# A change to a kernel

A Trainium2 kernel in Tile for eight cores. Each change is traced through the code before it is run; then its result is given, and at the end why.

## The reference

~~~python
import numpy as np
import jax
import jax.numpy as jnp
def _softmax(x, axis=-1):
    return jax.nn.softmax(x, axis=axis)
def _gelu(x):
    return jax.nn.gelu(x, approximate=True)
def _silu(x):
    return jax.nn.silu(x)
def _sigmoid(x):
    return jax.nn.sigmoid(x)
def _layernorm(x, axis=-1, eps=1e-05):
    m = jnp.mean(x, axis=axis, keepdims=True)
    v = jnp.var(x, axis=axis, keepdims=True)
    return (x - m) / jnp.sqrt(v + eps)
def _scatter_add(tgt, idx, src, axis=0):
    return tgt.at[idx].add(src)
def _segment_sum(src, seg, n):
    return jax.ops.segment_sum(src, seg, n)
kernel_name = 'mk_seq_preln_d1_jaxref_r4_2909f6'
def setup_float32(seed: int=0):
    np.random.seed(seed)
    _w = jnp.asarray
    def _L0_attn_setup():
        import jax, jax.numpy as jnp
        import numpy as np
        B, S, D, H = (2, 512, 256, 16)
        HD = D // H
        key = jax.random.key(0)
        k0, k1, k2 = jax.random.split(key, 3)
        return {'x': jax.random.normal(k0, (B, S, D), jnp.float32), 'qkv_w': jax.random.normal(k1, (D, 3 * D), jnp.float32) / np.sqrt(D).astype(np.float32), 'qkv_b': jnp.zeros((3 * D,), jnp.float32), 'out_w': jax.random.normal(k2, (D, D), jnp.float32) / np.sqrt(D).astype(np.float32), 'out_b': jnp.zeros((D,), jnp.float32)}
    _L0_attn_in = _L0_attn_setup()
    def _L0_ffn_setup():
        import jax, jax.numpy as jnp
        import numpy as np
        B, L, D = (2, 256, 256)
        HID, E, K = (512, 8, 2)
        key = jax.random.key(0)
        ks = jax.random.split(key, 4)
        std = 0.02
        return {'x': jax.random.normal(ks[0], (B, L, D), dtype=jnp.float32), 'router_scale': jnp.ones((D,), dtype=jnp.float32), 'router_w': jax.random.normal(ks[1], (D, E), dtype=jnp.float32) * std, 'gating_w': jax.random.normal(ks[2], (E, 2, HID, D), dtype=jnp.float32) * std, 'linear_w': jax.random.normal(ks[3], (E, HID, D), dtype=jnp.float32) * std, 'per_expert_scale': jnp.ones((E,), dtype=jnp.float32)}
    _L0_ffn_in = _L0_ffn_setup()
    _d = {'L0_attn_x': _L0_attn_in['x'], 'L0_attn_qkv_w': _L0_attn_in['qkv_w'], 'L0_attn_qkv_b': _L0_attn_in['qkv_b'], 'L0_attn_out_w': _L0_attn_in['out_w'], 'L0_attn_out_b': _L0_attn_in['out_b'], 'L0_ffn_router_scale': _L0_ffn_in['router_scale'], 'L0_ffn_router_w': _L0_ffn_in['router_w'], 'L0_ffn_gating_w': _L0_ffn_in['gating_w'], 'L0_ffn_linear_w': _L0_ffn_in['linear_w'], 'L0_ffn_per_expert_scale': _L0_ffn_in['per_expert_scale']}
    _x0 = _d['L0_attn_x']
    _d['L0_attn_x'] = jax.random.normal(jax.random.fold_in(jax.random.key(0), 1), (8, 1024, 256), dtype=_x0.dtype)
    del _x0
    return _d
def reference_float32(L0_attn_x, L0_attn_qkv_w, L0_attn_qkv_b, L0_attn_out_w, L0_attn_out_b, L0_ffn_router_scale, L0_ffn_router_w, L0_ffn_gating_w, L0_ffn_linear_w, L0_ffn_per_expert_scale):
    def _L0_attn_ref(x, qkv_w, qkv_b, out_w, out_b):
        import jax, jax.numpy as jnp
        import numpy as np
        B, S, D, H = (2, 512, 256, 16)
        HD = D // H
        b, s, d = x.shape
        h, hd = (H, d // H)
        scale = 1.0 / np.sqrt(hd).astype(np.float32)
        qkv = (x @ qkv_w + qkv_b).reshape(b, s, 3, h, hd)
        q, k, v = (qkv[:, :, 0], qkv[:, :, 1], qkv[:, :, 2])
        logits = jnp.einsum('bqhd,bkhd->bhqk', q, k)
        causal_mask = jnp.triu(jnp.ones((s, s), bool), 1)
        logits = jnp.where(causal_mask, -jnp.inf, logits) * scale
        att = jax.nn.softmax(logits, axis=-1)
        out = jnp.einsum('bhqk,bkhd->bqhd', att, v).reshape(b, s, d)
        return out @ out_w + out_b
    def _L0_ffn_ref(x, router_scale, router_w, gating_w, linear_w, per_expert_scale):
        import jax, jax.numpy as jnp
        import numpy as np
        B, L, D = (2, 256, 256)
        HID, E, K = (512, 8, 2)
        d = x.shape[-1]
        var = jnp.mean(jnp.square(x), axis=-1, keepdims=True)
        r_in = x * jax.lax.rsqrt(var + 1e-06)
        r_in = r_in * jax.lax.rsqrt(jnp.array(d, dtype=r_in.dtype)) * router_scale
        logits = jnp.dot(r_in, router_w).astype(jnp.float32)
        probs = jax.nn.softmax(logits, axis=-1)
        _, top_k_idx = jax.lax.top_k(logits, K)
        indicator = jax.nn.one_hot(top_k_idx, probs.shape[-1], dtype=probs.dtype)
        gate_weights = indicator.sum(axis=-2) * probs
        renorm = jnp.sum(gate_weights, axis=-1, keepdims=True)
        renorm = jnp.where(renorm > 0.0, renorm, 1.0)
        weights = probs / renorm
        top_k_w = jnp.take_along_axis(weights, top_k_idx, axis=-1)
        combine = jnp.einsum('blke,blk->ble', indicator, top_k_w)
        combine = combine * per_expert_scale
        gate0 = jnp.einsum('bld,ehd->bleh', x, gating_w[:, 0])
        gate1 = jnp.einsum('bld,ehd->bleh', x, gating_w[:, 1])
        act = jax.nn.gelu(gate0) * gate1
        out = jnp.einsum('bleh,ehd,ble->bld', act, linear_w, combine)
        return out.astype(x.dtype)
    x = L0_attn_x
    x = x + _L0_attn_ref(_layernorm(x, axis=-1), L0_attn_qkv_w, L0_attn_qkv_b, L0_attn_out_w, L0_attn_out_b)
    x = x + _L0_ffn_ref(_layernorm(x, axis=-1), L0_ffn_router_scale, L0_ffn_router_w, L0_ffn_gating_w, L0_ffn_linear_w, L0_ffn_per_expert_scale)
    return x
_drawn_inputs = setup_float32
def setup_float32(seed=0):
    import zlib
    import numpy as np
    out = dict(_drawn_inputs(seed))
    spreads = {'L0_attn_qkv_b': (0.0, 0.1),
     'L0_attn_out_b': (0.0, 0.1),
     'L0_ffn_router_scale': (1.0, 0.6),
     'L0_ffn_per_expert_scale': (1.0, 0.6)}
    factors = {'L0_ffn_router_w': 3.619, 'L0_ffn_gating_w': 3.128, 'L0_ffn_linear_w': 3.125}
    for name, (base, spread) in spreads.items():
        noise = np.random.default_rng([zlib.crc32(name.encode()), seed]).standard_normal(out[name].shape)
        drawn = base * np.exp(spread * noise) if base else spread * noise
        out[name] = jnp.asarray(drawn.astype(out[name].dtype))
    for name, factor in factors.items():
        out[name] = (out[name] * factor).astype(out[name].dtype)
    return out
def setup_inputs():
    return {k: jnp.asarray(v).astype(jnp.bfloat16) for k, v in setup_float32(0).items()}
def reference(**inputs):
    out = reference_float32(**{k: v.astype(jnp.float32) for k, v in inputs.items()})
    return jax.tree.map(lambda v: v.astype(jnp.bfloat16), out)
~~~

## The kernel

This version passes the check below.

~~~python
import concourse.bass as bass
import concourse.tile as tile
from concourse import mybir
BF = mybir.dt.bfloat16
HF = mybir.dt.float16
F32 = mybir.dt.float32
I32 = mybir.dt.int32
U32 = mybir.dt.uint32
ALU = mybir.AluOpType
ACT = mybir.ActivationFunctionType
ET = mybir.EngineType
NT = 1024
D = 256
H = 16
HD = 16
E = 8
HID = 512
CH = 256
NCH = NT // CH
C = 128
def input_shard_spec():
    return {"L0_attn_x": (("core_a", "core_b", "hbm"), None, None)}
def bcast(ap, n):
    return ap.unsqueeze(len(ap.shape)).to_broadcast(list(ap.shape) + [n])
class K:
    def __init__(self, tc, ins, outs):
        self.tc, self.nc, self.ins, self.outs = tc, tc.nc, ins, outs
    def run(self):
        tc = self.tc
        with (
            tc.sbuf_pool(name="const", bufs=1) as self.cp,
            tc.sbuf_pool(name="work", bufs=2) as self.wp,
            tc.psum_pool(name="ps", bufs=3) as self.ps,
            tc.psum_pool(name="pm", bufs=2) as self.pm,
        ):
            self.setup()
            self.load_x()
            self.load_w()
            for t in range(NCH):
                self.qkv(t)
            for t in range(NCH):
                self.attn(t)
                self.post(t)
                if t > 0:
                    self.moe(t - 1)
                    self.send(t - 1)
            self.moe(NCH - 1)
            self.send(NCH - 1)
    def t(self, pool, shape, dt, name, **kw):
        return pool.tile(shape, dt, name=name, tag=kw.pop("tag", name), **kw)
    def setup(self):
        nc, cp = self.nc, self.cp
        self.ident = self.t(cp, [128, 128], HF, "ident")
        nc.gpsimd.memset(self.ident[:], 1.0)
        nc.gpsimd.affine_select(out=self.ident[:], in_=self.ident[:], compare_op=ALU.is_equal, fill=0.0,
                                base=0, pattern=[[-1, 128]], channel_multiplier=1)
        self.ident32 = self.t(cp, [128, 128], F32, "ident32")
        nc.vector.tensor_copy(self.ident32[:], self.ident[:])
        self.tri = self.t(cp, [128, 128], BF, "tri")
        nc.gpsimd.memset(self.tri[:], 1.0)
        nc.gpsimd.affine_select(out=self.tri[:], in_=self.tri[:], compare_op=ALU.is_gt, fill=0.0,
                                base=0, pattern=[[1, 128]], channel_multiplier=-1)
        self.ones = self.t(cp, [128, 128], BF, "ones")
        nc.vector.memset(self.ones[:], 1.0)
        self.mhalf = self.t(cp, [128, 8], F32, "mhalf")
        nc.vector.memset(self.mhalf[:], -0.5)
        pid_i = self.t(cp, [128, 1], I32, "pid_i")
        nc.gpsimd.iota(pid_i[:], pattern=[[0, 1]], base=0, channel_multiplier=1)
        pid_b = self.t(cp, [128, 1], I32, "pid_b")
        nc.vector.tensor_scalar(pid_b[:], pid_i[:], 16, None, op0=ALU.bitwise_and)
        self.par = self.t(cp, [128, 2], F32, "par")
        nc.vector.tensor_scalar(self.par[:, 0:1], pid_b[:], 0, None, op0=ALU.is_equal)
        nc.vector.tensor_scalar(self.par[:, 1:2], pid_b[:], 16, None, op0=ALU.is_equal)
        io_i = self.t(cp, [128, 8], I32, "io_i")
        nc.gpsimd.iota(io_i[:], pattern=[[1, 8]], base=0, channel_multiplier=0)
        self.iota8 = self.t(cp, [128, 8], F32, "iota8")
        nc.vector.tensor_copy(self.iota8[:], io_i[:])
        self.ebase = self.t(cp, [128, 8], F32, "ebase")
        nc.vector.tensor_scalar(self.ebase[:], self.iota8[:], float(C), None, op0=ALU.mult)
    def load_x(self):
        nc, cp = self.nc, self.cp
        x = self.ins["L0_attn_x"]
        self.x = []
        for t in range(NCH):
            xt = self.t(cp, [128, 2, D], BF, f"x{t}")
            nc.sync.dma_start(out=xt[:], in_=x[0, t * CH:(t + 1) * CH, :].rearrange("(j p) d -> p j d", p=128))
            self.x.append(xt)
    def load_w(self):
        nc, cp, ins = self.nc, self.cp, self.ins
        self.wqkv = self.t(cp, [128, 2, 768], BF, "wqkv")
        nc.scalar.dma_start(out=self.wqkv[:], in_=ins["L0_attn_qkv_w"].rearrange("(k p) n -> p k n", p=128))
        qb = self.t(cp, [128, 6], BF, "qb")
        nc.scalar.dma_start(out=qb[:], in_=ins["L0_attn_qkv_b"].rearrange("(c p) -> p c", p=128), allow_slow_non_contiguous=True)
        self.qb = self.t(cp, [128, 6], F32, "qb32")
        nc.vector.tensor_copy(self.qb[:], qb[:])
        self.kbm = self.t(cp, [128, 2, 2], F32, "kbm")
        for p in range(2):
            for g in range(2):
                nc.vector.tensor_mul(self.kbm[:, p, g:g + 1], self.qb[:, 2 + g:3 + g], self.par[:, p:p + 1])
        self.wo = self.t(cp, [128, 2, D], BF, "wo")
        nc.scalar.dma_start(out=self.wo[:], in_=ins["L0_attn_out_w"].rearrange("(k p) n -> p k n", p=128))
        ob = self.t(cp, [1, D], BF, "ob")
        nc.scalar.dma_start(out=ob[:], in_=ins["L0_attn_out_b"][:].unsqueeze(0))
        vb = self.t(cp, [128, 2], BF, "vb")
        nc.vector.tensor_copy(vb[:], qb[:, 4:6])
        pb = self.t(self.pm, [1, 512], F32, "pb", tag="m")
        for k in range(2):
            nc.tensor.matmul(pb[:, 0:D], lhsT=vb[:, k:k + 1], rhs=self.wo[:, k, :], start=(k == 0), stop=(k == 1))
        ob32 = self.t(cp, [1, D], F32, "ob32")
        nc.vector.tensor_tensor(ob32[:], pb[:, 0:D], ob[:], op=ALU.add)
        self.obh = self.t(cp, [1, D], BF, "obh")
        self.obl = self.t(cp, [1, D], BF, "obl")
        nc.vector.tensor_copy(self.obh[:], ob32[:])
        nc.vector.tensor_tensor(self.obl[:], ob32[:], self.obh[:], op=ALU.subtract)
        rw = self.t(cp, [128, 2, E], BF, "rw")
        nc.scalar.dma_start(out=rw[:], in_=ins["L0_ffn_router_w"].rearrange("(k p) e -> p k e", p=128))
        rsc = self.t(cp, [128, 2], BF, "rsc")
        nc.scalar.dma_start(out=rsc[:], in_=ins["L0_ffn_router_scale"].rearrange("(k p) -> p k", p=128), allow_slow_non_contiguous=True)
        self.wr = self.t(cp, [128, 2, E], F32, "wr")
        for k in range(2):
            nc.vector.tensor_scalar(self.wr[:, k, :], rw[:, k, :], rsc[:, k:k + 1], 1.0 / 16.0, op0=ALU.mult, op1=ALU.mult)
        pes = self.t(cp, [1, E], BF, "pes")
        nc.scalar.dma_start(out=pes[:], in_=ins["L0_ffn_per_expert_scale"][:].unsqueeze(0))
        pp = self.t(self.pm, [128, 512], F32, "pp", tag="m")
        nc.tensor.matmul(pp[:, 0:E], lhsT=self.ones[0:1, :], rhs=pes[:], start=True, stop=True)
        self.pes = self.t(cp, [128, E], F32, "pes32")
        nc.vector.tensor_copy(self.pes[:], pp[:, 0:E])
        self.wg = [[None, None] for _ in range(E)]
        self.wl = []
        gw = ins["L0_ffn_gating_w"]
        for e in range(E):
            for g in range(2):
                w = self.t(cp, [128, 2, HID], BF, f"wg{e}_{g}")
                nc.sync.dma_start_transpose(out=w[:], in_=gw[e, g, :, :])
                self.wg[e][g] = w
        for e in range(E):
            w = self.t(cp, [128, 4, D], BF, f"wl{e}")
            nc.sync.dma_start(out=w[:], in_=ins["L0_ffn_linear_w"][e].rearrange("(m p) d -> p m d", p=128))
            self.wl.append(w)
        zero = self.t(cp, [128, 8 * D], HF, "zero")
        nc.gpsimd.memset(zero[:], 0.0)
        self.xg, self.yg = [], []
        for t in range(NCH):
            xg = nc.dram_tensor(f"xg{t}", [E * C, D], HF)
            yg = nc.dram_tensor(f"yg{t}", [E * C, D], BF)
            nc.sync.dma_start(out=xg[:, :].rearrange("(p j) d -> p (j d)", p=128), in_=zero[:])
            self.xg.append(xg)
            self.yg.append(yg)
        self.qT, self.kT, self.v = {}, {}, {}
        self.x2, self.slot, self.wt = {}, {}, {}
        self.sc = {}
    def ln(self, xin, n, name):
        nc, wp = self.nc, self.wp
        mv = self.t(wp, [128, n, 2], F32, name + "mv")
        for j in range(n):
            st = self.t(wp, [128, 6], F32, name + "st", bufs=4)
            nc.vector.bn_stats(st[:], xin(j))
            nc.vector.bn_aggr(mv[:, j, :], st[:])
        ve = self.t(wp, [128, n], F32, name + "ve")
        nc.gpsimd.tensor_scalar(ve[:], mv[:, :, 1], 1e-5, None, op0=ALU.add)
        rs = self.t(wp, [128, n], F32, name + "rs")
        nc.gpsimd.tensor_tensor(rs[:], ve[:], self.mhalf[:, 0:n], op=ALU.pow)
        return mv, rs
    def qkv(self, t):
        nc, wp, cp = self.nc, self.wp, self.cp
        xt = self.x[t]
        mv, rs = self.ln(lambda j: xt[:, j, :], 2, "a")
        h = self.t(wp, [128, 2, D], HF, "h")
        for j in range(2):
            nc.vector.tensor_scalar(h[:, j, :], xt[:, j, :], mv[:, j, 0:1], rs[:, j:j + 1], op0=ALU.subtract, op1=ALU.mult)
        pt = self.t(self.pm, [128, 2, 2, 128], HF, "pt", tag="m")
        for j in range(2):
            for k in range(2):
                nc.tensor.transpose(pt[:, k, j, :], h[:, j, k * 128:(k + 1) * 128], self.ident[:])
        hT = self.t(wp, [128, 2, CH], HF, "hT")
        nc.vector.tensor_copy(hT[:], pt[:].rearrange("p k j q -> p k (j q)"))
        qT = self.t(cp, [128, 2, CH], HF, f"qT{t}")
        kT = self.t(cp, [128, 2, 2, CH], HF, f"kT{t}")
        v = self.t(cp, [128, 2, H, HD + 1], HF, f"v{t}")
        nc.gpsimd.memset(v[:, :, :, HD:HD + 1], 1.0)
        pq = self.t(self.pm, [128, 2, CH], F32, "pq", tag="m")
        for g in range(2):
            for k in range(2):
                nc.tensor.matmul(pq[:, g, :], lhsT=self.wqkv[:, k, g * 128:(g + 1) * 128], rhs=hT[:, k, :], start=(k == 0), stop=(k == 1))
        for g in range(2):
            nc.scalar.activation(qT[:, g, :], pq[:, g, :], ACT.Identity, bias=self.qb[:, g:g + 1])
        pk = self.t(self.pm, [128, 2, CH], F32, "pk", tag="m")
        for g in range(2):
            for k in range(2):
                nc.tensor.matmul(pk[:, g, :], lhsT=self.wqkv[:, k, 256 + g * 128:256 + (g + 1) * 128], rhs=hT[:, k, :], start=(k == 0), stop=(k == 1))
        for g in range(2):
            for p in range(2):
                nc.vector.tensor_scalar(kT[:, p, g, :], pk[:, g, :], self.par[:, p:p + 1], self.kbm[:, p, g:g + 1], op0=ALU.mult, op1=ALU.add)
        pv = self.t(self.pm, [128, 2, D], F32, "pv", tag="m")
        for j in range(2):
            for k in range(2):
                nc.tensor.matmul(pv[:, j, :], lhsT=hT[:, k, j * 128:(j + 1) * 128], rhs=self.wqkv[:, k, 512:768], start=(k == 0), stop=(k == 1))
        nc.vector.tensor_copy(v[:, :, :, 0:HD], pv[:].rearrange("p j (h d) -> p j h d", h=H))
        self.qT[t], self.kT[t], self.v[t] = qT, kT, v
    def attn(self, t):
        nc, wp = self.nc, self.wp
        qT = self.qT[t]
        at = self.t(wp, [128, 2, D], HF, "at")
        for G in range(2):
            for par in range(2):
                P = {}
                for c in range(t + 1):
                    w = 512 if c < t else 384
                    for half in range(2):
                        s_ps = self.t(self.ps, [128, 2, 512], F32, "s", tag="s")
                        for s2 in range(2):
                            s = half * 2 + s2
                            r = slice(32 * s, 32 * s + 32)
                            nc.tensor.matmul(s_ps[:, s2, 0:256], lhsT=self.kT[c][r, par, G, 0:128], rhs=qT[r, G, :],
                                             start=True, stop=True, tile_position=(32 * s, 0))
                            lo = 0 if c < t else 128
                            nc.tensor.matmul(s_ps[:, s2, 256:256 + 256 - lo], lhsT=self.kT[c][r, par, G, 128:256], rhs=qT[r, G, lo:256],
                                             start=True, stop=True, tile_position=(32 * s, 0))
                        p_sb = self.t(wp, [128, 2, 512], HF, "p", bufs=12)
                        nc.scalar.activation(p_sb[:, :, 0:w], s_ps[:, :, 0:w], ACT.Exp, scale=0.25, bias=-2.0)
                        if c == t:
                            dv = p_sb[:].rearrange("p s (a b) -> p s a b", a=2)[:, :, :, 0:128]
                            nc.gpsimd.affine_select(out=dv, in_=dv, compare_op=ALU.is_ge, fill=0.0, base=0,
                                                    pattern=[[0, 2], [0, 2], [1, 128]], channel_multiplier=-1)
                        P[(c, half)] = p_sb
                acc = self.t(self.pm, [128, 2, 4, HD + 1], F32, "acc", tag="m")
                for s in range(4):
                    hh = 8 * G + 2 * s + par
                    for qb in range(2):
                        n = 2 * t + qb + 1
                        for kb in range(n):
                            c, j = kb // 2, kb % 2
                            if c < t:
                                off = j * 256 + qb * 128
                            else:
                                off = (qb * 128) if j == 0 else 256
                            nc.tensor.matmul(acc[:, qb, s, :], lhsT=P[(c, s // 2)][:, s % 2, off:off + 128],
                                             rhs=self.v[c][:, j, hh, :], start=(kb == 0), stop=(kb == n - 1))
                rec = self.t(wp, [128, 2, 4], F32, "rec")
                nc.vector.reciprocal(rec[:], acc[:, :, :, HD])
                av = at[:].rearrange("p j (g s a d) -> p j g s a d", g=2, s=4, a=2)[:, :, G, :, par, :]
                nc.vector.tensor_tensor(av, acc[:, :, :, 0:HD], bcast(rec[:], HD), op=ALU.mult)
        self.at = at
    def post(self, t):
        nc, wp, cp = self.nc, self.wp, self.cp
        at = self.at
        pt = self.t(self.pm, [128, 2, 2, 128], HF, "pt2", tag="m")
        for j in range(2):
            for k in range(2):
                nc.tensor.transpose(pt[:, k, j, :], at[:, j, k * 128:(k + 1) * 128], self.ident[:])
        aT = self.t(wp, [128, 2, CH], HF, "aT")
        nc.vector.tensor_copy(aT[:], pt[:].rearrange("p k j q -> p k (j q)"))
        po = self.t(self.pm, [128, 2, D], F32, "po", tag="m")
        for j in range(2):
            nc.tensor.matmul(po[:, j, :], lhsT=self.ones[0:1, :], rhs=self.obh[:], start=True, stop=False)
            nc.tensor.matmul(po[:, j, :], lhsT=self.ones[0:1, :], rhs=self.obl[:], start=False, stop=False)
            for k in range(2):
                nc.tensor.matmul(po[:, j, :], lhsT=aT[:, k, j * 128:(j + 1) * 128], rhs=self.wo[:, k, :], start=False, stop=(k == 1))
        x2 = self.t(wp, [128, 2, D], F32, "x2", bufs=3)
        nc.vector.tensor_tensor(x2[:], po[:], self.x[t][:], op=ALU.add)
        self.x2[t] = x2
        mv, rs = self.ln(lambda j: x2[:, j, :], 2, "b")
        h32 = self.t(wp, [128, 2, D], F32, "h32")
        hb = self.t(wp, [128, 2, D], HF, "hb")
        for j in range(2):
            nc.vector.tensor_scalar(h32[:, j, :], x2[:, j, :], mv[:, j, 0:1], rs[:, j:j + 1], op0=ALU.subtract, op1=ALU.mult)
        nc.vector.tensor_copy(hb[:], h32[:])
        rr = self.t(wp, [128, 2], F32, "rr")
        nc.gpsimd.tensor_tensor(rr[:], rs[:], rs[:], op=ALU.mult)
        nc.gpsimd.tensor_tensor(rr[:], rr[:], mv[:, :, 1], op=ALU.mult)
        nc.gpsimd.tensor_scalar(rr[:], rr[:], 1e-6, None, op0=ALU.add)
        nc.gpsimd.tensor_tensor(rr[:], rr[:], self.mhalf[:, 0:2], op=ALU.pow)
        p32 = self.t(self.pm, [128, 2, 2, 128], F32, "p32", tag="m")
        for j in range(2):
            for k in range(2):
                nc.tensor.transpose(p32[:, k, j, :], h32[:, j, k * 128:(k + 1) * 128], self.ident32[:])
        h32T = self.t(wp, [128, 2, CH], F32, "h32T")
        nc.vector.tensor_copy(h32T[:], p32[:].rearrange("p k j q -> p k (j q)"))
        pl = self.t(self.pm, [128, 4, 2, 8], F32, "pl", tag="m")
        for j in range(2):
            for k in range(2):
                nc.tensor.matmul(pl[:, 0, j, :], lhsT=h32T[:, k, j * 128:(j + 1) * 128], rhs=self.wr[:, k, :], start=(k == 0), stop=(k == 1))
        lg = self.t(wp, [128, 2, 8], F32, "lg")
        nc.vector.tensor_copy(lg[:], pl[:, 0, :, :])
        m8 = self.t(wp, [128, 2, 8], F32, "m8")
        i8 = self.t(wp, [128, 2, 8], U32, "i8")
        for j in range(2):
            nc.vector.max(m8[:, j, :], lg[:, j, :])
            nc.vector.max_index(i8[:, j, :], m8[:, j, :], lg[:, j, :])
        i2 = self.t(wp, [128, 2, 2], F32, "i2")
        nc.vector.tensor_copy(i2[:], i8[:, :, 0:2])
        mk = self.t(wp, [128, 2, 2, 8], F32, "mk")
        nc.vector.tensor_tensor(mk[:], self.iota8[:].unsqueeze(1).unsqueeze(1).to_broadcast([128, 2, 2, 8]), bcast(i2[:], 8), op=ALU.is_equal)
        sel = self.t(wp, [128, 2, 8], BF, "sel")
        nc.vector.tensor_tensor(sel[:], mk[:, :, 0, :], mk[:, :, 1, :], op=ALU.add)
        pc = self.t(self.pm, [128, 2, 8], F32, "pc", tag="m")
        nc.tensor.matmul(pc[:, 0, :], lhsT=self.tri[:], rhs=sel[:, 0, :], start=True, stop=True)
        nc.tensor.matmul(pc[:, 1, :], lhsT=self.ones[:], rhs=sel[:, 0, :], start=True, stop=False)
        nc.tensor.matmul(pc[:, 1, :], lhsT=self.tri[:], rhs=sel[:, 1, :], start=False, stop=True)
        ps_ = self.t(wp, [128, 2, 8], F32, "pos")
        nc.vector.tensor_scalar(ps_[:], pc[:], float(C), 1.0e6, op0=ALU.is_ge, op1=ALU.mult)
        nc.vector.tensor_tensor(ps_[:], ps_[:], pc[:], op=ALU.add)
        nc.vector.tensor_tensor(ps_[:], ps_[:], self.ebase[:].unsqueeze(1).to_broadcast([128, 2, 8]), op=ALU.add)
        tmp = self.t(wp, [128, 2, 2, 8], F32, "tmp")
        nc.vector.tensor_tensor(tmp[:], mk[:], ps_[:].unsqueeze(2).to_broadcast([128, 2, 2, 8]), op=ALU.mult)
        sl = self.t(wp, [128, 2, 2], F32, "sl")
        nc.vector.tensor_reduce(sl[:], tmp[:], axis=mybir.AxisListType.X, op=ALU.add)
        slot = self.t(wp, [128, 4], U32, "slot", bufs=3)
        nc.vector.tensor_copy(slot[:], sl[:].rearrange("p j w -> p (j w)"))
        self.slot[t] = slot
        scat = []
        for j in range(2):
            for w in range(2):
                ins_ = nc.gpsimd.indirect_dma_start(
                    out=self.xg[t][:, :], out_offset=bass.IndirectOffsetOnAxis(ap=slot[:, 2 * j + w:2 * j + w + 1], axis=0),
                    in_=hb[:, j, :], in_offset=None, bounds_check=E * C - 1, oob_is_err=False)
                for prev in scat:
                    self.tc.declare_no_dep(ins_.ins, prev.ins, reason="rows of two scatters never coincide")
                scat.append(ins_)
        wt = self.t(wp, [128, 2, 2], F32, "wt", bufs=3)
        dl = self.t(wp, [128, 2], F32, "dl")
        nc.vector.tensor_tensor(dl[:], m8[:, :, 1], m8[:, :, 0], op=ALU.subtract)
        nc.vector.tensor_tensor(dl[:], dl[:], rr[:], op=ALU.mult)
        ex = self.t(wp, [128, 2], F32, "ex")
        nc.scalar.activation(ex[:], dl[:], ACT.Exp)
        dn = self.t(wp, [128, 2], F32, "dn")
        nc.vector.tensor_scalar(dn[:], ex[:], 1.0, None, op0=ALU.add)
        nc.vector.reciprocal(wt[:, :, 0], dn[:])
        nc.vector.tensor_tensor(wt[:, :, 1], wt[:, :, 0], ex[:], op=ALU.mult)
        tmp2 = self.t(wp, [128, 2, 2, 8], F32, "tmp2")
        nc.vector.tensor_tensor(tmp2[:], mk[:], self.pes[:].unsqueeze(1).unsqueeze(1).to_broadcast([128, 2, 2, 8]), op=ALU.mult)
        pe = self.t(wp, [128, 2, 2], F32, "pe")
        nc.vector.tensor_reduce(pe[:], tmp2[:], axis=mybir.AxisListType.X, op=ALU.add)
        nc.vector.tensor_tensor(wt[:], wt[:], pe[:], op=ALU.mult)
        self.wt[t] = wt
    def moe(self, t):
        nc, wp, cp = self.nc, self.wp, self.cp
        S = E * C
        nb = S // 128
        xs = self.t(wp, [128, nb, D], HF, "xs", bufs=1)
        nc.sync.dma_start(out=xs[:], in_=self.xg[t][:, :].rearrange("(b p) d -> p b d", p=128))
        xT = self.t(wp, [128, 2, S], HF, "xT")
        for k in range(2):
            pt = self.t(self.pm, [128, nb, 128], HF, "pt3", tag="m")
            for b in range(nb):
                nc.tensor.transpose(pt[:, b, :], xs[:, b, k * 128:(k + 1) * 128], self.ident[:])
            nc.vector.tensor_copy(xT[:, k, :], pt[:].rearrange("p b q -> p (b q)"))
        g0 = self.t(wp, [128, E, 4, C], BF, "g0", bufs=1)
        for e in range(E):
            pg = self.t(self.pm, [128, 4, C], F32, "pg", tag="m")
            for m in range(4):
                for k in range(2):
                    nc.tensor.matmul(pg[:, m, :], lhsT=self.wg[e][0][:, k, m * 128:(m + 1) * 128], rhs=xT[:, k, e * C:(e + 1) * C], start=(k == 0), stop=(k == 1))
            nc.vector.tensor_copy(g0[:, e, :, :], pg[:])
        ge = self.t(wp, [128, E, 4, C], BF, "ge", bufs=1)
        nc.scalar.activation(ge[:], g0[:], ACT.Gelu_apprx_tanh)
        ys = self.t(wp, [C, E, D], BF, "ys")
        for e2 in range(E // 2):
            py = self.t(self.pm, [C, 2, D], F32, "py", tag="m")
            for i in range(2):
                e = e2 * 2 + i
                pg = self.t(self.pm, [128, 4, C], F32, "pg1", tag="m")
                for m in range(4):
                    for k in range(2):
                        nc.tensor.matmul(pg[:, m, :], lhsT=self.wg[e][1][:, k, m * 128:(m + 1) * 128], rhs=xT[:, k, e * C:(e + 1) * C], start=(k == 0), stop=(k == 1))
                ac = self.t(wp, [128, 4, C], BF, "ac", bufs=3)
                nc.vector.tensor_tensor(ac[:], pg[:], ge[:, e, :, :], op=ALU.mult)
                for m in range(4):
                    nc.tensor.matmul(py[:, i, :], lhsT=ac[:, m, :], rhs=self.wl[e][:, m, :], start=(m == 0), stop=(m == 3))
            nc.vector.tensor_copy(ys[:, 2 * e2:2 * e2 + 2, :], py[:])
        nc.sync.dma_start(out=self.yg[t][:, :].rearrange("(e c) d -> c e d", e=E), in_=ys[:])
        slot, wt, x2 = self.slot[t], self.wt[t], self.x2[t]
        res = self.t(wp, [128, 2, D], BF, "res")
        for j in range(2):
            g = []
            for w in range(2):
                gt = self.t(wp, [128, D], BF, f"gt{w}", bufs=4)
                nc.gpsimd.indirect_dma_start(
                    out=gt[:], out_offset=None, in_=self.yg[t][:, :],
                    in_offset=bass.IndirectOffsetOnAxis(ap=slot[:, 2 * j + w:2 * j + w + 1], axis=0),
                    bounds_check=E * C - 1, oob_is_err=False)
                g.append(gt)
            y = self.t(wp, [128, D], F32, "y")
            nc.vector.scalar_tensor_tensor(y[:], g[0][:], wt[:, j, 0:1], x2[:, j, :], op0=ALU.mult, op1=ALU.add)
            nc.vector.scalar_tensor_tensor(res[:, j, :], g[1][:], wt[:, j, 1:2], y[:], op0=ALU.mult, op1=ALU.add)
        self.res = res
    def send(self, t):
        nc, tc, wp = self.nc, self.tc, self.wp
        res = self.res
        ev = self.t(wp, [128, 8, 2, D], BF, "ev")
        with tc.collective(replica_groups=[list(range(8))], shared_outs=[ev[:]], sems=1) as cc:
            (recv,) = cc.sems
            cc.remote_dma_broadcast_einops(ev[:].rearrange("p r j d -> p r (j d)"), res[:].rearrange("p j d -> p (j d)"), remote_sem=recv, repeat="R p f -> S p R f")
            cc.wait_inc(recv, 16, acquire=[ev[:]])
        out = self.outs[0]
        for j in range(2):
            nc.sync.dma_start(out=out[:, t * CH + j * 128:t * CH + (j + 1) * 128, :].rearrange("r p d -> p r d"), in_=ev[:, :, j, :])
def kernel(tc, ins, outs):
    K(tc, ins, outs).run()
~~~

## The check

Each version is built for the chip and then run in the instruction-level simulator with its race detector on. The run must end, and the outputs must be finite and agree with the reference within bounds. A version can fail by a data race, a semaphore race, a deadlock, NaN or inf, wrong values, a read of memory that it has not written, or a refusal by the build. The simulator fills memory that was never written with NaN and refuses most reads of bytes that still belong to an earlier tile. Tile gives a tile its slot at its first write; tiles of one tag take their slots in the order in which the code first writes them, while other ready work may be reordered; a deadlock over slots is found when the kernel is built.

## Change 1, to the kernel above

~~~diff
--- before.py
+++ after.py
@@ -33,19 +33,51 @@
             tc.psum_pool(name="ps", bufs=3) as self.ps,
             tc.psum_pool(name="pm", bufs=2) as self.pm,
         ):
+            self.load_x()
             self.setup()
-            self.load_x()
             self.load_w()
-            for t in range(NCH):
-                self.qkv(t)
-            for t in range(NCH):
-                self.attn(t)
-                self.post(t)
-                if t > 0:
-                    self.moe(t - 1)
-                    self.send(t - 1)
-            self.moe(NCH - 1)
-            self.send(NCH - 1)
+            self.load_w2()
+            with tc.manual_schedule():
+                self.program()
+    def program(self):
+        q = [self.qkv(0), self.qkv(1)]
+        while q:
+            q = [g for g in q if next(g, 0) is None]
+        batches = []
+        for t in range(NCH):
+            for G in range(2):
+                for par in range(2):
+                    for c in [t] + list(range(t)):
+                        batches.append((t, G, par, c))
+        nb = len(batches)
+        units = []
+        chains = []
+        qk = [self.qkv(2), self.qkv(3)]
+        self.scores(batches[0])
+        for n, (t, G, par, c) in enumerate(batches):
+            if n + 1 < nb:
+                tn = batches[n + 1][0]
+                if tn != t and tn >= 2:
+                    for _ in qk[tn - 2]:
+                        pass
+                self.scores(batches[n + 1])
+            if n + 1 == nb or batches[n + 1][1:3] != (G, par):
+                self.av(t, G, par)
+                if n + 1 == nb or batches[n + 1][0] != t:
+                    chains.append(self.post(t, self.at[t], units, chains))
+            if t < 2:
+                next(qk[t], 0)
+            len0 = len(chains)
+            chains[:] = [g for g in list(chains) if next(g, 0) is None] + chains[len0:]
+            left = nb - n
+            k = -(-len(units) // left) if t < 3 else -(-len(units) // left)
+            for _ in range(min(len(units), max(2, min(k, 4)))):
+                units.pop(0)()
+        while chains or units:
+            if units:
+                units.pop(0)()
+            len0 = len(chains)
+            chains[:] = [g for g in list(chains) if next(g, 0) is None] + chains[len0:]
     def t(self, pool, shape, dt, name, **kw):
         return pool.tile(shape, dt, name=name, tag=kw.pop("tag", name), **kw)
     def setup(self):
@@ -125,6 +157,8 @@
         nc.tensor.matmul(pp[:, 0:E], lhsT=self.ones[0:1, :], rhs=pes[:], start=True, stop=True)
         self.pes = self.t(cp, [128, E], F32, "pes32")
         nc.vector.tensor_copy(self.pes[:], pp[:, 0:E])
+    def load_w2(self):
+        nc, cp, ins = self.nc, self.cp, self.ins
         self.wg = [[None, None] for _ in range(E)]
         self.wl = []
         gw = ins["L0_ffn_gating_w"]
@@ -148,7 +182,8 @@
             self.yg.append(yg)
         self.qT, self.kT, self.v = {}, {}, {}
         self.x2, self.slot, self.wt = {}, {}, {}
-        self.sc = {}
+        self.at = {}
+        self.P = {}
     def ln(self, xin, n, name):
         nc, wp = self.nc, self.wp
         mv = self.t(wp, [128, n, 2], F32, name + "mv")
@@ -168,12 +203,14 @@
         h = self.t(wp, [128, 2, D], HF, "h")
         for j in range(2):
             nc.vector.tensor_scalar(h[:, j, :], xt[:, j, :], mv[:, j, 0:1], rs[:, j:j + 1], op0=ALU.subtract, op1=ALU.mult)
+        yield
         pt = self.t(self.pm, [128, 2, 2, 128], HF, "pt", tag="m")
         for j in range(2):
             for k in range(2):
                 nc.tensor.transpose(pt[:, k, j, :], h[:, j, k * 128:(k + 1) * 128], self.ident[:])
         hT = self.t(wp, [128, 2, CH], HF, "hT")
         nc.vector.tensor_copy(hT[:], pt[:].rearrange("p k j q -> p k (j q)"))
+        yield
         qT = self.t(cp, [128, 2, CH], HF, f"qT{t}")
         kT = self.t(cp, [128, 2, 2, CH], HF, f"kT{t}")
         v = self.t(cp, [128, 2, H, HD + 1], HF, f"v{t}")
@@ -184,6 +221,7 @@
                 nc.tensor.matmul(pq[:, g, :], lhsT=self.wqkv[:, k, g * 128:(g + 1) * 128], rhs=hT[:, k, :], start=(k == 0), stop=(k == 1))
         for g in range(2):
             nc.scalar.activation(qT[:, g, :], pq[:, g, :], ACT.Identity, bias=self.qb[:, g:g + 1])
+        yield
         pk = self.t(self.pm, [128, 2, CH], F32, "pk", tag="m")
         for g in range(2):
             for k in range(2):
@@ -191,75 +229,76 @@
         for g in range(2):
             for p in range(2):
                 nc.vector.tensor_scalar(kT[:, p, g, :], pk[:, g, :], self.par[:, p:p + 1], self.kbm[:, p, g:g + 1], op0=ALU.mult, op1=ALU.add)
+        yield
         pv = self.t(self.pm, [128, 2, D], F32, "pv", tag="m")
         for j in range(2):
             for k in range(2):
                 nc.tensor.matmul(pv[:, j, :], lhsT=hT[:, k, j * 128:(j + 1) * 128], rhs=self.wqkv[:, k, 512:768], start=(k == 0), stop=(k == 1))
         nc.vector.tensor_copy(v[:, :, :, 0:HD], pv[:].rearrange("p j (h d) -> p j h d", h=H))
         self.qT[t], self.kT[t], self.v[t] = qT, kT, v
-    def attn(self, t):
+    def scores(self, bt):
         nc, wp = self.nc, self.wp
+        t, G, par, c = bt
         qT = self.qT[t]
-        at = self.t(wp, [128, 2, D], HF, "at")
-        for G in range(2):
-            for par in range(2):
-                P = {}
-                for c in range(t + 1):
-                    w = 512 if c < t else 384
-                    for half in range(2):
-                        s_ps = self.t(self.ps, [128, 2, 512], F32, "s", tag="s")
-                        for s2 in range(2):
-                            s = half * 2 + s2
-                            r = slice(32 * s, 32 * s + 32)
-                            nc.tensor.matmul(s_ps[:, s2, 0:256], lhsT=self.kT[c][r, par, G, 0:128], rhs=qT[r, G, :],
-                                             start=True, stop=True, tile_position=(32 * s, 0))
-                            lo = 0 if c < t else 128
-                            nc.tensor.matmul(s_ps[:, s2, 256:256 + 256 - lo], lhsT=self.kT[c][r, par, G, 128:256], rhs=qT[r, G, lo:256],
-                                             start=True, stop=True, tile_position=(32 * s, 0))
-                        p_sb = self.t(wp, [128, 2, 512], HF, "p", bufs=12)
-                        nc.scalar.activation(p_sb[:, :, 0:w], s_ps[:, :, 0:w], ACT.Exp, scale=0.25, bias=-2.0)
-                        if c == t:
-                            dv = p_sb[:].rearrange("p s (a b) -> p s a b", a=2)[:, :, :, 0:128]
-                            nc.gpsimd.affine_select(out=dv, in_=dv, compare_op=ALU.is_ge, fill=0.0, base=0,
-                                                    pattern=[[0, 2], [0, 2], [1, 128]], channel_multiplier=-1)
-                        P[(c, half)] = p_sb
-                acc = self.t(self.pm, [128, 2, 4, HD + 1], F32, "acc", tag="m")
-                for s in range(4):
-                    hh = 8 * G + 2 * s + par
-                    for qb in range(2):
-                        n = 2 * t + qb + 1
-                        for kb in range(n):
-                            c, j = kb // 2, kb % 2
-                            if c < t:
-                                off = j * 256 + qb * 128
-                            else:
-                                off = (qb * 128) if j == 0 else 256
-                            nc.tensor.matmul(acc[:, qb, s, :], lhsT=P[(c, s // 2)][:, s % 2, off:off + 128],
-                                             rhs=self.v[c][:, j, hh, :], start=(kb == 0), stop=(kb == n - 1))
-                rec = self.t(wp, [128, 2, 4], F32, "rec")
-                nc.vector.reciprocal(rec[:], acc[:, :, :, HD])
-                av = at[:].rearrange("p j (g s a d) -> p j g s a d", g=2, s=4, a=2)[:, :, G, :, par, :]
-                nc.vector.tensor_tensor(av, acc[:, :, :, 0:HD], bcast(rec[:], HD), op=ALU.mult)
-        self.at = at
-    def post(self, t):
+        w = 512 if c < t else 384
+        lo = 0 if c < t else 128
+        for half in range(2):
+            s_ps = self.t(self.ps, [128, 2, 512], F32, "s", tag="s")
+            for kb in range(2):
+                for s2 in range(2):
+                    s = half * 2 + s2
+                    r = slice(32 * s, 32 * s + 32)
+                    o = slice(0, 256) if kb == 0 else slice(256, 512 - lo)
+                    nc.tensor.matmul(s_ps[:, s2, o], lhsT=self.kT[c][r, par, G, kb * 128:(kb + 1) * 128],
+                                     rhs=qT[r, G, (lo if kb else 0):256], start=True, stop=True, tile_position=(32 * s, 0))
+            p_sb = self.t(wp, [128, 2, 512], HF, "p", bufs=12)
+            nc.scalar.activation(p_sb[:, :, 0:w], s_ps[:, :, 0:w], ACT.Exp, scale=0.25, bias=-2.0)
+            if c == t:
+                dv = p_sb[:].rearrange("p s (a b) -> p s a b", a=2)[:, :, :, 0:128]
+                nc.gpsimd.affine_select(out=dv, in_=dv, compare_op=ALU.is_ge, fill=0.0, base=0,
+                                        pattern=[[0, 2], [0, 2], [1, 128]], channel_multiplier=-1)
+            self.P[(c, half)] = p_sb
+    def av(self, t, G, par):
+        nc, wp = self.nc, self.wp
+        P = self.P
+        if t not in self.at:
+            self.at[t] = self.t(wp, [128, 2, D], HF, "at")
+        at = self.at[t]
+        acc = self.t(self.pm, [128, 2, 4, HD + 1], F32, "acc", tag="m")
+        for s in range(4):
+            hh = 8 * G + 2 * s + par
+            for qb in range(2):
+                kbs = [2 * t + j for j in range(qb + 1)] + list(range(2 * t))
+                for i, kb in enumerate(kbs):
+                    c, j = kb // 2, kb % 2
+                    off = (j * 256 + qb * 128) if c < t else (qb * 128 if j == 0 else 256)
+                    nc.tensor.matmul(acc[:, qb, s, :], lhsT=P[(c, s // 2)][:, s % 2, off:off + 128],
+                                     rhs=self.v[c][:, j, hh, :], start=(i == 0), stop=(i == len(kbs) - 1))
+        rec = self.t(wp, [128, 2, 4], F32, "rec")
+        nc.vector.reciprocal(rec[:], acc[:, :, :, HD])
+        av = at[:].rearrange("p j (g s a d) -> p j g s a d", g=2, s=4, a=2)[:, :, G, :, par, :]
+        nc.vector.tensor_tensor(av, acc[:, :, :, 0:HD], bcast(rec[:], HD), op=ALU.mult)
+    def post(self, t, at, units, chains):
         nc, wp, cp = self.nc, self.wp, self.cp
-        at = self.at
         pt = self.t(self.pm, [128, 2, 2, 128], HF, "pt2", tag="m")
         for j in range(2):
             for k in range(2):
                 nc.tensor.transpose(pt[:, k, j, :], at[:, j, k * 128:(k + 1) * 128], self.ident[:])
         aT = self.t(wp, [128, 2, CH], HF, "aT")
         nc.vector.tensor_copy(aT[:], pt[:].rearrange("p k j q -> p k (j q)"))
+        yield
         po = self.t(self.pm, [128, 2, D], F32, "po", tag="m")
         for j in range(2):
             nc.tensor.matmul(po[:, j, :], lhsT=self.ones[0:1, :], rhs=self.obh[:], start=True, stop=False)
             nc.tensor.matmul(po[:, j, :], lhsT=self.ones[0:1, :], rhs=self.obl[:], start=False, stop=False)
             for k in range(2):
                 nc.tensor.matmul(po[:, j, :], lhsT=aT[:, k, j * 128:(j + 1) * 128], rhs=self.wo[:, k, :], start=False, stop=(k == 1))
-        x2 = self.t(wp, [128, 2, D], F32, "x2", bufs=3)
+        yield
+        x2 = self.t(wp, [128, 2, D], F32, "x2", bufs=4)
         nc.vector.tensor_tensor(x2[:], po[:], self.x[t][:], op=ALU.add)
         self.x2[t] = x2
         mv, rs = self.ln(lambda j: x2[:, j, :], 2, "b")
+        yield
         h32 = self.t(wp, [128, 2, D], F32, "h32")
         hb = self.t(wp, [128, 2, D], HF, "hb")
         for j in range(2):
@@ -270,18 +309,21 @@
         nc.gpsimd.tensor_tensor(rr[:], rr[:], mv[:, :, 1], op=ALU.mult)
         nc.gpsimd.tensor_scalar(rr[:], rr[:], 1e-6, None, op0=ALU.add)
         nc.gpsimd.tensor_tensor(rr[:], rr[:], self.mhalf[:, 0:2], op=ALU.pow)
+        yield
         p32 = self.t(self.pm, [128, 2, 2, 128], F32, "p32", tag="m")
         for j in range(2):
             for k in range(2):
                 nc.tensor.transpose(p32[:, k, j, :], h32[:, j, k * 128:(k + 1) * 128], self.ident32[:])
         h32T = self.t(wp, [128, 2, CH], F32, "h32T")
         nc.vector.tensor_copy(h32T[:], p32[:].rearrange("p k j q -> p k (j q)"))
+        yield
         pl = self.t(self.pm, [128, 4, 2, 8], F32, "pl", tag="m")
         for j in range(2):
             for k in range(2):
                 nc.tensor.matmul(pl[:, 0, j, :], lhsT=h32T[:, k, j * 128:(j + 1) * 128], rhs=self.wr[:, k, :], start=(k == 0), stop=(k == 1))
         lg = self.t(wp, [128, 2, 8], F32, "lg")
         nc.vector.tensor_copy(lg[:], pl[:, 0, :, :])
+        yield
         m8 = self.t(wp, [128, 2, 8], F32, "m8")
         i8 = self.t(wp, [128, 2, 8], U32, "i8")
         for j in range(2):
@@ -293,6 +335,7 @@
         nc.vector.tensor_tensor(mk[:], self.iota8[:].unsqueeze(1).unsqueeze(1).to_broadcast([128, 2, 2, 8]), bcast(i2[:], 8), op=ALU.is_equal)
         sel = self.t(wp, [128, 2, 8], BF, "sel")
         nc.vector.tensor_tensor(sel[:], mk[:, :, 0, :], mk[:, :, 1, :], op=ALU.add)
+        yield
         pc = self.t(self.pm, [128, 2, 8], F32, "pc", tag="m")
         nc.tensor.matmul(pc[:, 0, :], lhsT=self.tri[:], rhs=sel[:, 0, :], start=True, stop=True)
         nc.tensor.matmul(pc[:, 1, :], lhsT=self.ones[:], rhs=sel[:, 0, :], start=True, stop=False)
@@ -305,9 +348,10 @@
         nc.vector.tensor_tensor(tmp[:], mk[:], ps_[:].unsqueeze(2).to_broadcast([128, 2, 2, 8]), op=ALU.mult)
         sl = self.t(wp, [128, 2, 2], F32, "sl")
         nc.vector.tensor_reduce(sl[:], tmp[:], axis=mybir.AxisListType.X, op=ALU.add)
-        slot = self.t(wp, [128, 4], U32, "slot", bufs=3)
+        slot = self.t(wp, [128, 4], U32, "slot", bufs=4)
         nc.vector.tensor_copy(slot[:], sl[:].rearrange("p j w -> p (j w)"))
         self.slot[t] = slot
+        yield
         scat = []
         for j in range(2):
             for w in range(2):
@@ -317,7 +361,7 @@
                 for prev in scat:
                     self.tc.declare_no_dep(ins_.ins, prev.ins, reason="rows of two scatters never coincide")
                 scat.append(ins_)
-        wt = self.t(wp, [128, 2, 2], F32, "wt", bufs=3)
+        wt = self.t(wp, [128, 2, 2], F32, "wt", bufs=4)
         dl = self.t(wp, [128, 2], F32, "dl")
         nc.vector.tensor_tensor(dl[:], m8[:, :, 1], m8[:, :, 0], op=ALU.subtract)
         nc.vector.tensor_tensor(dl[:], dl[:], rr[:], op=ALU.mult)
@@ -333,65 +377,106 @@
         nc.vector.tensor_reduce(pe[:], tmp2[:], axis=mybir.AxisListType.X, op=ALU.add)
         nc.vector.tensor_tensor(wt[:], wt[:], pe[:], op=ALU.mult)
         self.wt[t] = wt
-    def moe(self, t):
-        nc, wp, cp = self.nc, self.wp, self.cp
+        yield
+        xs = self.t(wp, [128, E * C // 128, D], HF, "xs", bufs=1)
+        nc.sync.dma_start(out=xs[:], in_=self.xg[t][:, :].rearrange("(b p) d -> p b d", p=128))
+        for _ in range(3):
+            yield
+        units.extend(self.moe(t, xs, chains))
+    def moe(self, t, xs, chains):
+        nc, wp = self.nc, self.wp
         S = E * C
         nb = S // 128
-        xs = self.t(wp, [128, nb, D], HF, "xs", bufs=1)
-        nc.sync.dma_start(out=xs[:], in_=self.xg[t][:, :].rearrange("(b p) d -> p b d", p=128))
+        us = []
         xT = self.t(wp, [128, 2, S], HF, "xT")
-        for k in range(2):
+        ge = self.t(wp, [128, E, 4, C], BF, "ge", bufs=1)
+        ys = self.t(wp, [C, E, D], BF, "ys")
+        last = t == NCH - 1
+        def tr(k):
             pt = self.t(self.pm, [128, nb, 128], HF, "pt3", tag="m")
             for b in range(nb):
                 nc.tensor.transpose(pt[:, b, :], xs[:, b, k * 128:(k + 1) * 128], self.ident[:])
             nc.vector.tensor_copy(xT[:, k, :], pt[:].rearrange("p b q -> p (b q)"))
-        g0 = self.t(wp, [128, E, 4, C], BF, "g0", bufs=1)
-        for e in range(E):
-            pg = self.t(self.pm, [128, 4, C], F32, "pg", tag="m")
+        def gate(e, g, pg):
             for m in range(4):
                 for k in range(2):
-                    nc.tensor.matmul(pg[:, m, :], lhsT=self.wg[e][0][:, k, m * 128:(m + 1) * 128], rhs=xT[:, k, e * C:(e + 1) * C], start=(k == 0), stop=(k == 1))
-            nc.vector.tensor_copy(g0[:, e, :, :], pg[:])
-        ge = self.t(wp, [128, E, 4, C], BF, "ge", bufs=1)
-        nc.scalar.activation(ge[:], g0[:], ACT.Gelu_apprx_tanh)
-        ys = self.t(wp, [C, E, D], BF, "ys")
-        for e2 in range(E // 2):
-            py = self.t(self.pm, [C, 2, D], F32, "py", tag="m")
-            for i in range(2):
-                e = e2 * 2 + i
-                pg = self.t(self.pm, [128, 4, C], F32, "pg1", tag="m")
-                for m in range(4):
-                    for k in range(2):
-                        nc.tensor.matmul(pg[:, m, :], lhsT=self.wg[e][1][:, k, m * 128:(m + 1) * 128], rhs=xT[:, k, e * C:(e + 1) * C], start=(k == 0), stop=(k == 1))
-                ac = self.t(wp, [128, 4, C], BF, "ac", bufs=3)
-                nc.vector.tensor_tensor(ac[:], pg[:], ge[:, e, :, :], op=ALU.mult)
-                for m in range(4):
-                    nc.tensor.matmul(py[:, i, :], lhsT=ac[:, m, :], rhs=self.wl[e][:, m, :], start=(m == 0), stop=(m == 3))
-            nc.vector.tensor_copy(ys[:, 2 * e2:2 * e2 + 2, :], py[:])
-        nc.sync.dma_start(out=self.yg[t][:, :].rearrange("(e c) d -> c e d", e=E), in_=ys[:])
+                    nc.tensor.matmul(pg[:, m * C:(m + 1) * C], lhsT=self.wg[e][g][:, k, m * 128:(m + 1) * 128], rhs=xT[:, k, e * C:(e + 1) * C],
+                                     start=(k == 0), stop=(k == 1))
+        def gate0():
+            for e in range(E):
+                pg = self.t(self.pm, [128, 4 * C], F32, "pg", tag="m")
+                gate(e, 0, pg)
+                nc.scalar.activation(ge[:, e, :, :].rearrange("p m c -> p (m c)"), pg[:], ACT.Gelu_apprx_tanh)
+        acs, pys = {}, {}
+        def gate1(e):
+            pg = self.t(self.pm, [128, 4 * C], F32, "pg1", tag="m")
+            gate(e, 1, pg)
+            mul(e, pg[:])
+        def mul(e, pg):
+            ac = self.t(wp, [128, 4, C], BF, "ac", bufs=3)
+            nc.vector.tensor_tensor(ac[:].rearrange("p m c -> p (m c)"), pg, ge[:, e, :, :].rearrange("p m c -> p (m c)"), op=ALU.mult)
+            acs[e] = ac
+        def both(e):
+            pg = self.t(self.ps, [128, 2, 512], F32, "pg2", tag="s")
+            gate(e, 0, pg[:, 0, :])
+            nc.scalar.activation(ge[:, e, :, :].rearrange("p m c -> p (m c)"), pg[:, 0, :], ACT.Gelu_apprx_tanh)
+            gate(e, 1, pg[:, 1, :])
+            mul(e, pg[:, 1, :])
+        def down(e):
+            if e % 2 == 0:
+                pys[e // 2] = self.t(self.pm, [C, 2, D], F32, "py", tag="m")
+            py = pys[e // 2]
+            for m in range(4):
+                nc.tensor.matmul(py[:, e % 2, :], lhsT=acs[e][:, m, :], rhs=self.wl[e][:, m, :], start=(m == 0), stop=(m == 3))
+            if e % 2 == 1:
+                nc.vector.tensor_copy(ys[:, e - 1:e + 1, :], py[:])
+            if e == E - 1:
+                nc.sync.dma_start(out=self.yg[t][:, :].rearrange("(e c) d -> c e d", e=E), in_=ys[:])
+                chains.append(self.combine(t))
+        us.append(lambda: tr(0))
+        us.append(lambda: tr(1))
+        if last:
+            seq = []
+            for e in range(E + 2):
+                if e < E:
+                    seq.append((both, e))
+                if e >= 2:
+                    seq.append((down, e - 2))
+        else:
+            us.append(gate0)
+            seq = []
+            for e in range(0, E, 2):
+                seq += [(gate1, e), (gate1, e + 1), (down, e), (down, e + 1)]
+        for f, e in seq:
+            us.append(lambda f=f, e=e: f(e))
+        return us
+    def combine(self, t):
+        nc, tc, wp = self.nc, self.tc, self.wp
+        yield
         slot, wt, x2 = self.slot[t], self.wt[t], self.x2[t]
         res = self.t(wp, [128, 2, D], BF, "res")
-        for j in range(2):
-            g = []
+        g = {}
+        for j in range(2):
             for w in range(2):
                 gt = self.t(wp, [128, D], BF, f"gt{w}", bufs=4)
                 nc.gpsimd.indirect_dma_start(
                     out=gt[:], out_offset=None, in_=self.yg[t][:, :],
                     in_offset=bass.IndirectOffsetOnAxis(ap=slot[:, 2 * j + w:2 * j + w + 1], axis=0),
                     bounds_check=E * C - 1, oob_is_err=False)
-                g.append(gt)
+                g[j, w] = gt
+        yield
+        yield
+        for j in range(2):
             y = self.t(wp, [128, D], F32, "y")
-            nc.vector.scalar_tensor_tensor(y[:], g[0][:], wt[:, j, 0:1], x2[:, j, :], op0=ALU.mult, op1=ALU.add)
-            nc.vector.scalar_tensor_tensor(res[:, j, :], g[1][:], wt[:, j, 1:2], y[:], op0=ALU.mult, op1=ALU.add)
-        self.res = res
-    def send(self, t):
-        nc, tc, wp = self.nc, self.tc, self.wp
-        res = self.res
+            nc.vector.scalar_tensor_tensor(y[:], g[j, 0][:], wt[:, j, 0:1], x2[:, j, :], op0=ALU.mult, op1=ALU.add)
+            nc.vector.scalar_tensor_tensor(res[:, j, :], g[j, 1][:], wt[:, j, 1:2], y[:], op0=ALU.mult, op1=ALU.add)
         ev = self.t(wp, [128, 8, 2, D], BF, "ev")
         with tc.collective(replica_groups=[list(range(8))], shared_outs=[ev[:]], sems=1) as cc:
             (recv,) = cc.sems
             cc.remote_dma_broadcast_einops(ev[:].rearrange("p r j d -> p r (j d)"), res[:].rearrange("p j d -> p (j d)"), remote_sem=recv, repeat="R p f -> S p R f")
             cc.wait_inc(recv, 16, acquire=[ev[:]])
+        for _ in range(4):
+            yield
         out = self.outs[0]
         for j in range(2):
             nc.sync.dma_start(out=out[:, t * CH + j * 128:t * CH + (j + 1) * 128, :].rearrange("r p d -> p r d"), in_=ev[:, :, j, :])
~~~

### Trace

1. The diff, in order.
 - `run`: `load_x` moves ahead of `setup`, `load_w2` is split off, and the loops are replaced by `program()` under `manual_schedule`.
 - `program`: builds 40 batches `(t, G, par, c)`, with c=t first. It calls `scores` one batch ahead of `av`, and steps `chains`, `units` and the `qkv` generators.
 - `load_w2`: sets `self.at = {}` and `self.P = {}`.
 - `qkv`: four yields; tags `m`, `h`, `hT`.
 - `scores`: tag `s` (3 slots of two banks), tag `p` (12 slots), writes `self.P[(c, half)]`.
 - `av`: reads `self.P`; tiles `at`, `acc`.
 - `post`: yields; `x2`, `slot` and `wt` go to 4 buffers; `xs` is loaded here.
 - `moe`: becomes units; `g0` goes away, `gate` reads both weights, and `both` uses tag `s`.
 - `combine`: the gathers, the result, the collective and the output DMA.

2. Do names exist before use? `load_x` needs `self.ins`, `self.nc` and `self.cp`, all set before it. `load_w2` runs before `program`, so `wg`, `xg`, `qT`, `at` and `P` are all set. `next(g, 0) is None` keeps a generator that yielded and drops one that ended. The first `while` therefore completes qkv(0) and qkv(1) before `scores(batches[0])`.

3. Are the later qkv parts complete in time? t=0 has batches n=0..3, t=1 has 4..11, t=2 has 12..23 and t=3 has 24..39. qkv(2) is advanced four times in n=0..3, as far as the yield before `pv`. At n=11, `tn=2` exhausts it ahead of `scores(batches[12])`. qkv(3) takes five of the eight advances in n=4..11. During that overlap `hT` of qkv(2) holds one slot and qkv(3) the other, which is two of two. No slot is missing.

4. PSUM banks in `scores`: `s_ps` is 4096 bytes per partition, two banks. `s2=0` writes bank 0 and `s2=1` writes bank 1. Within a bank both kb matmuls use the same `tile_position=(32 * s, 0)`. The Trainium skill's PSUM page says different row tiles must not write one bank at once; here the two row tiles of a half sit in different banks, and the next half takes another slot. Three slots use 6 banks and `pm` uses 2, total 8, as before.

5. Can tag `m` (2 slots) deadlock? `py` is held from `down(e)` for even e through `down(e+1)`. Every other `m` tile is written and drained inside a single piece of code, so it needs just the second slot. The units of one t precede the next t's in the list, so two `py` tiles never live together. For the last t, `both` uses tag `s`. `ac` has 3 buffers: both(0), both(1) and both(2) hold three, and down(0) comes before both(3). That closes the question for these tags.

6. Does `xs` with one buffer get rewritten ahead of its transposes? post(0) is made at n=3 and takes step 1 in that iteration. Step 10 (the `xs` load) is n=12 and step 13 (`units.extend`) is n=15. Both transposes pop at n=15. post(1) is made at n=11, loads `xs` at n=20 and extends at n=23. The 19 units of t=0 pop two at a time over n=15..24, so the transposes of t=1 pop at n=24 and 25. post(2) is made at n=23 and loads at n=32, later than 25. It extends at n=35, where k=ceil(19/5)=4 and all 19 pop by n=39. post(3) loads in the final drain. `ge`, also single, is rewritten only after the previous t's units. No cycle appears.

7. Other buffers across overlapping chains: post(0) last uses `mk` and `m8` at step 9, n=11, while post(1) first writes them at step 7, n=17. `x2`, `slot` and `wt` have one buffer per t. `gt0` and `gt1` each need two per combine and have 4. `at[t]` is read in step 1 of `post`, immediately after its last `av`. These hold.

8. Operands in `gate`: C=128, so `pg[:, m * C:(m + 1) * C]` with m=0..3 covers 512 fp32, one bank. ScalarE reads PSUM and writes `ge` in SBUF, and VectorE takes one PSUM input, which the skill allows. In `both`, the gelu reads bank 0 of the slot while PE writes bank 1. SBUF loses `g0` (8 KiB) and gains one `x2` (2 KiB) plus trifles, so space shrinks.

9. Which tiles does `av` read? The writer is `self.P[(c, half)] = p_sb`, with no G or par in its key. The reader is `P = self.P`, then `lhsT=P[(c, s // 2)]`. Is an entry replaced between the two? By hand, for n=0: the batch is (0,0,0,0) and P[(0,0)], P[(0,1)] were set before the loop. The body first runs `self.scores(batches[n + 1])`, i.e. (0,0,1,0). It has c=0 and stores the par=1 tiles under the same keys. Next, `batches[n + 1][1:3] != (G, par)` is true and `av(0, 0, 0)` runs. It looks up P[(0,0)] and gets the exponentials of par=1, but multiplies by `self.v[c][:, j, hh, :]` with hh = 2s+0. The even heads thus use the odd heads' attention weights.

10. A middle trip: t=2 has groups of three batches, c=2,0,1. At n=14, batches[15]=(2,0,1,2) replaces P[(2,half)]; `av(2,0,0)` then mixes its own c=0,1 blocks with the diagonal block of the other parity. Last trip: at n=39 there is no further batch, so `av(3,1,1)` reads its own tiles. At n=3, 11 and 23 the next batch has key t+1, which does not touch P[(t,·)]. So three of four groups of each t are wrong.

11. Does that fault end as something other than wrong numbers? The replacement tile is a live one with columns 0..383 written, and `off` for c=t is 0, 128 or 256, so no unwritten byte is read. Tile sees the real access, so ordering is generated for it. A t=3 group writes 8 `p` tiles plus 2 ahead, so at most 10 of 12 are held. The denominator comes from the same mixed tiles with the ones column, is positive thanks to the diagonal, and stays finite.

12. Weighing: no slot, bank or ordering fault was found. The key collision in `self.P` is fixed when the code is traced and holds on every schedule. It swaps attention weights for 12 of 16 heads, which changes the residual and the router selection far beyond rounding. The forecast is a run that ends with finite, wrong outputs.

Verdict before the run: it gives wrong values (chance of passing: 3 in 100).

### Result

The version gave wrong values.

~~~text
AssertionError: relative error 2.308110e-01 > 2e-2
assert 0.23081099658042037 < 0.02
~~~

## Trying a fix

Step 9 found this fault: the message's relative error of 2.308110e-01 against the bound 2e-2 is that swap of attention weights. A repair must keep two batch groups apart in `self.P`, so both the store and the lookup need `t`, `G` and `par` in the key.

~~~diff
--- before.py
+++ after.py
@@ -258,5 +258,5 @@
                 nc.gpsimd.affine_select(out=dv, in_=dv, compare_op=ALU.is_ge, fill=0.0, base=0,
                                         pattern=[[0, 2], [0, 2], [1, 128]], channel_multiplier=-1)
-            self.P[(c, half)] = p_sb
+            self.P[(t, G, par, c, half)] = p_sb
     def av(self, t, G, par):
         nc, wp = self.nc, self.wp
@@ -273,5 +273,5 @@
                     c, j = kb // 2, kb % 2
                     off = (j * 256 + qb * 128) if c < t else (qb * 128 if j == 0 else 256)
-                    nc.tensor.matmul(acc[:, qb, s, :], lhsT=P[(c, s // 2)][:, s % 2, off:off + 128],
+                    nc.tensor.matmul(acc[:, qb, s, :], lhsT=P[(t, G, par, c, s // 2)][:, s % 2, off:off + 128],
                                      rhs=self.v[c][:, j, hh, :], start=(i == 0), stop=(i == len(kbs) - 1))
         rec = self.t(wp, [128, 2, 4], F32, "rec")
~~~

`av` now finds exactly the tiles that its own group stored, whatever batch `scores` issues ahead. The new risk is a deadlock over slots, since tiles are read after the next batch's writes: a group at t=3 has 8 `p` tiles and the lookahead adds 2, so 10 of 12 slots are in use and the next batch's writes need no slot that an unread tile holds. No allocation changes. A second numerical fault hidden by the first is possible but none is visible in the gate, down or combine code. Chance of passing: 91 in 100.

The patched version passed the check.

The run confirms the cause and the patch: the outputs now agree within the bounds, and no second fault appears. It does not show the behaviour on a chip, where the patched version was not run. The patch cures the fault at its only store and its only lookup. The try says that the key needs `t`, `G` and `par`, which is more than the order of the batches asks for: consecutive groups always differ in `par` and `scores` runs one batch ahead, so adding `par` alone would keep them apart. It adds no ordering and keeps the one-batch lookahead, so nothing of the change is given up.

## Why change 1 failed

A Python dict entry names only the last tile stored under its key. Before the change, `P = {}` was made afresh for each (G, par), filled and read before the next, so `(c, half)` was enough. Tile orders the accesses as traced and cannot restore the tile that was meant. A chip would be harmed too: the wrong operands are in the program itself.

The trace in hindsight. The forecast was right, and by the real cause. Step 9 decided it by running n=0 by hand, and step 10 recounted it for t=2 (n=14) and the last trip (n=39). Recounted: 40 batches, 19 units for each of t=0, 1 and 2, `xs` loads at n=12, 20 and 32, at most 10 of 12 `p` tiles; the patched version passed with those 12. One sentence of step 5 is false: it says that every tag `m` tile except `py` is written and drained inside a single piece of code. `po` is written in step 2 of `post` and read by the `x2` addition only after the next yield, in step 3. At n=24 `po` of t=2 and the `py` that `down(6)` of t=0 opened at n=23 hold both slots together. The next unit, `down(7)`, needs no new `m` tile and frees `py` before `tr(0)` asks for a slot, so this makes no deadlock and the forecast stands. The result settles step 11's question, since the run ended with finite numbers. Whether the router selection changed, as step 12 says, was not measured separately.

To carry over. When a nested loop is turned into a pipeline that produces one batch ahead of its consumer, check that the key of any table once made afresh per group now tells apart all groups whose entries are live together (every loop index in the key is enough, though fewer may do), and replay the group boundaries by hand.
